# A change to a kernel

A Trainium2 kernel in raw Bass. Each change is traced through the code before it is run; then its result is given, and at the end why.

## The inputs

The reference program's inputs, by name, type and shape:

~~~text
x: float32 [4, 512, 512]
ctx_2048: float32 [4, 512, 512]
L0_ffn_Wr: float32 [512, 8]
L0_ffn_Wg: float32 [8, 512, 512]
L0_ffn_Wu: float32 [8, 512, 512]
L0_ffn_Wd: float32 [8, 512, 512]
~~~

## The kernel

This version passes the check below. Parts that the changes do not touch are left out, as marked.

~~~python
from contextlib import ExitStack
import concourse.bass as bass
from concourse import mybir
F32 = mybir.dt.float32
F32R = mybir.dt.float32r
BF16 = mybir.dt.bfloat16
I32 = mybir.dt.int32
U32 = mybir.dt.uint32
ALU = mybir.AluOpType
ACT = mybir.ActivationFunctionType
AX_X = mybir.AxisListType.X
ds = bass.ds
P = 128
B, S, D = 4, 512, 512
E, F, TOPK = 8, 512, 2
KC = D // P
TB = S // P
NT = B * TB
HB = TB // 2
LN_EPS = 1e-5
FP8_MAX, ACT_EPS, W_EPS = 448.0, 1e-4, 1e-6
CAP = B * S + P
ZROW = E * CAP
NTILE = (TOPK * B * S + E * (P - 1)) // P
NFULL = TOPK * B * S // P
FLIGHT = 8
T_PAR, T_WREADY, T_ROW, T_PAD, T_FREE, T_LAST, T_LOW, T_TILES, T_END = 0, 40, 80, 120, 128, 136, 138, 139, 140
EXP_MASK = 0x7F800000
MIN_NORMAL = 2.0 ** -6
ROUND_AT = 1.5 * 2.0 ** 20
class Chain:
    def __init__(self, eng, sem, per, i, before=0):
        self.eng, self.sem, self.per, self.start, self.n = eng, sem, per, before + i * per, 0
    def add(self, ins):
        ins.then_inc(self.sem, 1)
        self.n += 1
    def sync(self):
        self.eng.wait_ge(self.sem, self.start + self.n)
    def sync_alone(self, wait_alone):
        wait_alone(self.eng, self.sem, self.start + self.n)
    def link(self, ins):
        self.add(ins)
        self.sync()
    def close(self):
        assert self.n == self.per, (self.n, self.per)
def xattn_moe(nc, x, ctx_in, Wr, Wg, Wu, Wd, out):
    with ExitStack() as ctx:
        def sb(name, shape, dt):
            return ctx.enter_context(nc.sbuf_tensor(name, shape, dt))
        def sem(name):
            return ctx.enter_context(nc.semaphore(name))
        x1 = sb("x1", [P, NT, D], F32)
        wsplit = sb("wsplit", [P, 2, 3, 2, KC, F], F32R)
        wraw = sb("wraw", [P, 2, KC, F], F32)
# ... lines 55 to 64 left out
        before = sb("before", [P, P], BF16)
        ones = sb("ones", [P, P], BF16)
        iot = sb("iot", [P, 64], I32)
        alti = sb("alti", [P, E], I32)
        io = sb("io", [P, 64], F32)
        alt = sb("alt", [P, E], F32)
# ... lines 71 to 74 left out
        stats = sb("stats", [P, 2, TB, 6], F32)
        mv = sb("mv", [P, 2, TB, 2], F32)
        sd = sb("sd", [P, 2, TB], F32)
        rstd = sb("rstd", [P, 2, TB], F32)
        nmr = sb("nmr", [P, 2, TB], F32)
        NB = TB * KC
        xmax = sb("xmax", [P, NB], F32)
        xsc = sb("xsc", [P, NB], F32)
        xinv = sb("xinv", [P, NB], F32)
        cmaxp = sb("cmaxp", [P, NB], F32)
        cmax = sb("cmax", [P, NB], F32)
        csc = sb("csc", [P, NB], F32)
        cinv = sb("cinv", [P, NB], F32)
        rl = sb("rl", [P, TB, E], F32)
        rl2 = sb("rl2", [P, TB, E], F32)
        eq = sb("eq", [P, TB, E], F32)
        top = sb("top", [P, 2, TB], F32)
        pick = sb("pick", [P, 2, TB], F32)
        oh = sb("oh", [P, 2, TB, E], F32)
        selb = sb("selb", [P, TB, E], BF16)
        cum = sb("cum", [P, TB + 1, E], BF16)
        place = sb("place", [P, TB, E], F32)
        slot = sb("slot", [P, TB, 2], F32)
        slot_i = sb("slot_i", [P, TB, 2], I32)
        oh_all = sb("oh_all", [P, 2, NT, E], F32)
        slot_all = sb("slot_all", [P, NT, 2], F32)
        lg_all = sb("lg_all", [P, NT, E], F32)
        m_all = sb("m_all", [P, NT], F32)
        yrow_i = sb("yrow_i", [P, NT, 2], I32)
        wmix = sb("wmix", [P, 2, NT], F32)
        count = sb("count", [P, 4, E], F32)
        tabf = sb("tabf", [P, T_END], F32)
        tab = sb("tab", [P, T_END], I32)
        small = sb("small", [P, 6, NT], F32)
        cT = wsplit[:, 1, 0, :, :, :]
        y2 = (y2_even, wraw[:, 1, :, :])
        rows, hid = magx[:, 0, :], magx[:, 1, :]
        sg, yt = magc[:, 0, :], magc[:, 1, :]
        rT, hT = xT[:, 0, :, :, :], xT[:, 1, :, :, :]
        zero = xq[:, 0, :]
        blank = wsplit[:, 0, 2, 1, 0, :].bitcast(F32)
        fetch_buf = (wraw[:, :, :, :].rearrange("p s k f -> p (s k) f"), cxq)
        spare = ctxq[:, :, :].rearrange("p t d -> p (t d)")
        le = spare[:, 0:NTILE * E].rearrange("p (t e) -> p t e", e=E)
        le2 = spare[:, 512:512 + NTILE * E].rearrange("p (t e) -> p t e", e=E)
        over = spare[:, 1024:1024 + E * NT].rearrange("p (e j) -> p e j", j=NT)
        expo = spare[:, 1152:1152 + NT * E].rearrange("p (t e) -> p t e", e=E)
        expo2 = spare[:, 1280:1280 + NT * E].rearrange("p (t e) -> p t e", e=E)
        ohm = spare[:, 1408:1408 + 2 * NT * E].rearrange("p (a e) -> p a e", e=E)
        ps = [ctx.enter_context(nc.psum_tensor(f"ps{i}", [P, 512], F32)) for i in range(8)]
        ps_T, ps_at, ps_small = ps[0:4], ps[4:6], ps[7]
        ps_g, ps_u, ps_y, ps_hT, ps_rT = ps[0], ps[1], ps[4], ps[5], ps[2]
        def logits_needed(b, lo):
            return b + 1 + (lo > 0)
        def turned_in(j):
            return (ps[6], ps_at[0], ps[6], ps_T[3])[j]
        def choice_bank(b, lo):
            return ps_small if b + 1 < B else ps_T[1 + lo // HB]
        grouped = nc.dram_tensor("grouped", [ZROW + P, D], F32, kind="Internal").ap()
        results = nc.dram_tensor("results", [NTILE * P, D], F32, kind="Internal").ap()
        x_rows = x.rearrange("b s d -> (b s) d")
        out_rows = out.rearrange("b s d -> (b s) d")
        weights = (Wg, Wu, Wd)
        x_loaded, ctx_loaded, wr_loaded = sem("x_loaded"), sem("ctx_loaded"), sem("wr_loaded")
        masks_ready, consts_ready, pool_set = sem("masks_ready"), sem("consts_ready"), sem("pool_set")
        dve_const = sem("dve_const")
        ctx_maxed, ctx_max_all, ctx_scaled = sem("ctx_maxed"), sem("ctx_max_all"), sem("ctx_scaled")
        x_scaled, ctx_quant, x_quant = sem("x_scaled"), sem("ctx_quant"), sem("x_quant")
        ln1_var, ln1_sd, ln1_ready, ln1_done = sem("ln1_var"), sem("ln1_sd"), sem("ln1_ready"), sem("ln1_done")
        ctx_magnified, ctx_biased, ctx_rounded, ctx_ready = sem("ctx_magnified"), sem("ctx_biased"), sem("ctx_rounded"), sem("ctx_ready")
        x_biased, x_rounded, xq_ready = sem("x_biased"), sem("x_rounded"), sem("xq_ready")
        cT_formed, cT_high, cT_low = sem("cT_formed"), sem("cT_high"), sem("cT_low")
        xT_formed, xT_high, xT_low = sem("xT_formed"), sem("xT_high"), sem("xT_low")
        attn_done, x1_ready, x1_stats = sem("attn_done"), sem("x1_ready"), sem("x1_stats")
        ln2_var, ln2_sd, ln2_ready, y2_ready = sem("ln2_var"), sem("ln2_sd"), sem("ln2_ready"), sem("y2_ready")
        yT_formed, yT_ready, logits_done = sem("yT_formed"), sem("yT_ready"), sem("logits_done")
        chosen, ranks_done, slots_ready = sem("chosen"), sem("ranks_done"), sem("slots_ready")
        scattered = sem("scattered")
        w_loaded = [sem("w_loaded0"), sem("w_loaded1")]
        w_split, w_ready = sem("w_split"), sem("w_ready")
        counts_done, pads_ready = sem("counts_done"), sem("pads_ready")
        table_ready, zero_ready = sem("table_ready"), sem("zero_ready")
        padded, rows_loaded = sem("padded"), sem("rows_loaded")
        rT_formed, rT_high, rT_low = sem("rT_formed"), sem("rT_high"), sem("rT_low")
        up_done, silu_done, hid_ready = sem("up_done"), sem("silu_done"), sem("hid_ready")
        hT_formed, hT_high, hT_low = sem("hT_formed"), sem("hT_high"), sem("hT_low")
        tiles_done, yt_ready, yt_stored = sem("tiles_done"), sem("yt_ready"), sem("yt_stored")
        exp_in, exp_done, mix_ready = sem("exp_in"), sem("exp_done"), sem("mix_ready")
        fetched_low = sem("fetched_low")
        fetched_high = [sem(f"fetched_high{s}") for s in range(FLIGHT)]
        low_mixed, row_ready, out_stored = sem("low_mixed"), sem("row_ready"), sem("out_stored")
        blank_ready, results_cleared = sem("blank_ready"), sem("results_cleared")
        waited = sem("waited")
        dve_l, dve_q, dve_a = sem("dve_l"), sem("dve_q"), sem("dve_a")
        dve_r, dve_t, dve_m = sem("dve_r"), sem("dve_t"), sem("dve_m")
        def wait_alone(eng, sem_, value):
            eng.wait_ge(sem_, value)
            eng.sem_inc(waited, 1)
        def table_value(eng, column, low, high=NTILE):
            return eng.value_load(tab[0:1, column:column + 1], min_val=low, max_val=high)
        def pad_expert(eng, e):
            pad = eng.value_load(tab[0:1, T_PAD + e:T_PAD + e + 1], min_val=0, max_val=ZROW - P)
            eng.dma_start(grouped[ds(pad, P), :], zero).then_inc(padded, 16)
        block = ctx.enter_context(nc.Block())
        @block.sync
        def _(sp):
            def load_x(b):
                sp.dma_start(x1[:, TB * b:TB * b + TB, :],
                             x_rows[S * b:S * b + S, :].rearrange("(t p) d -> p t d", p=P)).then_inc(x_loaded, 16)
            def load_ctx(b):
                sp.dma_start(ctxq[:, :, :], ctx_in[b].rearrange("(t p) d -> p t d", p=P)).then_inc(ctx_loaded, 16)
            load_ctx(0)
            load_x(0)
            sp.dma_start(wr[:, :, :], Wr.rearrange("(k p) e -> p k e", p=P)).then_inc(wr_loaded, 16)
            for b in range(1, B):
                sp.wait_ge(x_loaded, 16 * b)
                load_x(b)
            for b in range(1, B):
                sp.wait_ge(cT_formed, TB * b)
                load_ctx(b)
                sp.wait_ge(blank_ready, 1)
                part = NTILE // (B - 1)
                sp.dma_start(results[(b - 1) * part * P:b * part * P, :].rearrange("(t p) d -> p t d", p=P),
                             blank.unsqueeze(1).broadcast_to([P, part, D])).then_inc(results_cleared, 16)
            sp.wait_ge(zero_ready, 1)
            sp.dma_start(grouped[ZROW:ZROW + P, :], zero).then_inc(padded, 16)
            sp.wait_ge(pads_ready, 1)
            for e in range(E // 2):
                pad_expert(sp, e)
            sp.wait_ge(padded, 16 * (E + 1))
            sp.wait_ge(table_ready, 1)
            sp.wait_ge(scattered, 16 * 2 * NT)
            def load_rows(t):
                row = sp.value_load(tab[0:1, ds(T_ROW + t, 1)], min_val=0, max_val=ZROW)
                sp.dma_start(rows, grouped[ds(row, P), :]).then_inc(rows_loaded, 16)
            def store_result(t):
                sp.wait_ge(yt_ready, t + 1)
                sp.dma_start(results[ds(t * P, P), :], yt).then_inc(yt_stored, 16)
            load_rows(0)
            sp.wait_ge(rT_formed, 1)
            load_rows(1)
            sp.wait_ge(rT_formed, 2)
            load_rows(2)
            sp.wait_ge(results_cleared, 16 * (B - 1))
            def rows_and_result(t):
                sp.wait_ge(rT_formed, t + 2)
                load_rows(t + 2)
                store_result(t - 1)
            tiles_ = table_value(sp, T_TILES, NFULL)
            with sp.Fori(1, NFULL - 1) as t:
                rows_and_result(t)
            with sp.Fori(NFULL - 1, NTILE - 1) as t:
                with sp.If(t + 1 < tiles_):
                    rows_and_result(t)
            store_result(table_value(sp, T_LAST, NFULL - 2, NTILE - 2))
            store_result(table_value(sp, T_LAST + 1, NFULL - 1, NTILE - 1))
            with sp.Fori(0, NT) as i:
                sp.wait_ge(row_ready, i + 1)
                sp.dma_start(out_rows[ds(i * P, P), :],
                             x1[:, ds(i, 1), :].rearrange("p a d -> p (a d)")).then_inc(out_stored, 16)
            sp.wait_ge(out_stored, 16 * NT)
        @block.gpsimd
        def _(pool):
# ... lines 238 to 241 left out
            nc.gpsimd.iota(alti[:, :], pattern=[[0, E // 2], [-2, 2]], base=1, channel_multiplier=0).then_inc(pool_set, 1)
            pool.wait_ge(pool_set, 5)
            nc.gpsimd.affine_select(out=ident[:, :], in_=ident[:, :], compare_op=ALU.not_equal, fill=1.0,
                                    base=0, pattern=[[-1, P]], channel_multiplier=1).then_inc(masks_ready, 1)
            nc.gpsimd.affine_select(out=before[:, :], in_=before[:, :], compare_op=ALU.is_gt, fill=0.0,
                                    base=0, pattern=[[1, P]], channel_multiplier=-1).then_inc(masks_ready, 1)
            def load_weights(e, m, stage):
                src = weights[m][ds(e, 1)].rearrange("a (k p) f -> p (a k) f", p=P)
                pool.dma_start(wraw[:, stage, :, :], src).then_inc(w_loaded[stage], 16)
            def split_weights(m, slot_, stage, nth, count_before, last):
                wait_alone(pool, w_loaded[stage], 16 * (nth + 1))
                high, low = wsplit[:, slot_, m, 0, :, :], wsplit[:, slot_, m, 1, :, :]
                nc.gpsimd.tensor_scalar(high, wraw[:, stage, :, :], 1.0, 1.0, ALU.mult, ALU.mult).then_inc(w_split, 1)
                pool.wait_ge(w_split, count_before + 1)
                nc.gpsimd.tensor_tensor(low, wraw[:, stage, :, :], high.bitcast(F32),
                                        ALU.subtract).then_inc(w_split if last is None else w_ready, 1)
                if last is None:
                    wait_alone(pool, w_split, count_before + 2)
                else:
                    wait_alone(pool, w_ready, last)
            def ctx_max(b):
                pool.wait_ge(ctx_maxed, b + 1)
                nc.gpsimd.partition_all_reduce(cmax[:, :], cmaxp[:, :], P,
                                               bass.bass_isa.ReduceOp.max).then_inc(ctx_max_all, 1)
            def round_off(b, j, buf, mag, biased, rounded):
                pool.wait_ge(biased, TB * b + j + 1)
                nc.gpsimd.tensor_tensor(buf[:, j, :], buf[:, j, :], mag[:, j % 2, :], ALU.subtract).then_inc(rounded, 1)
            def ctx_bias(b, j):
                pool.wait_ge(ctx_magnified, TB * (b - 1) + j + 1)
                nc.gpsimd.tensor_tensor(ctxq[:, j, :], ctxq[:, j, :], magc[:, j % 2, :], ALU.add).then_inc(ctx_biased, 1)
            def quantisation(b):
                ctx_max(b)
                for j in range(TB):
                    if b > 0:
                        ctx_bias(b, j)
                    round_off(b, j, ctxq, magc, ctx_biased, ctx_rounded)
                for j in range(TB):
                    round_off(b, j, xq, magx, x_biased, x_rounded)
            def scatter(b, lo=0, n=TB):
                pool.wait_ge(slots_ready, b + 1 + (lo > 0))
                for j in range(lo, lo + n):
                    for c in range(2):
                        nc.gpsimd.indirect_dma_start(
                            grouped[:, :], bass.IndirectOffsetOnAxis(ap=slot_i[:, j, c:c + 1], axis=0),
                            y2[b % 2][:, j, :], None).then_inc(scattered, 16)
            load_weights(0, 0, 0)
            quantisation(0)
            split_weights(0, 0, 0, 0, 0, None)
            load_weights(0, 1, 0)
            quantisation(1)
            split_weights(1, 0, 0, 1, 2, None)
            load_weights(0, 2, 0)
            quantisation(2)
            scatter(0)
            quantisation(3)
            scatter(1)
            pool.wait_ge(results_cleared, 16 * (B - 1))
            split_weights(2, 0, 0, 2, 4, 1)
            load_weights(1, 0, 0)
            scatter(2)
            scatter(3, 0, HB)
            scatter(3, HB, HB)
            pool.wait_ge(attn_done, NT)
            split_weights(0, 1, 0, 3, 5, None)
            pool.wait_ge(rows_loaded, 32)
            load_weights(1, 2, 0)
            pool.wait_ge(scattered, 32 * NT)
            load_weights(1, 1, 1)
            split_weights(1, 1, 1, 0, 7, None)
            load_weights(2, 0, 1)
            split_weights(2, 1, 0, 4, 9, 2)
            load_weights(2, 1, 0)
            pool.wait_ge(table_ready, 1)
            def expert(e, slot_, nth0, nth1, before_, first_stage, load_next):
                free = pool.value_load(tab[0:1, ds(T_FREE + e - 2, 1)], min_val=1, max_val=NTILE + 1)
                wait_alone(pool, tiles_done, free)
                a, z = first_stage, 1 - first_stage
                n = [nth0, nth1]
                split_weights(0, slot_, a, n[a], before_, None)
                load_weights(e, 2, a)
                split_weights(1, slot_, z, n[z], before_ + 2, None)
                if load_next:
                    load_weights(e + 1, 0, z)
                split_weights(2, slot_, a, n[a] + 1, before_ + 4, e + 1)
                if load_next:
                    load_weights(e + 1, 1, a)
            with pool.Fori(0, E // 2 - 2) as q:
                expert(2 + 2 * q, 0, 5 + 3 * q, 1 + 3 * q, 10 + 10 * q, 1, True)
                expert(3 + 2 * q, 1, 6 + 3 * q, 3 + 3 * q, 15 + 10 * q, 0, True)
            expert(E - 2, 0, 11, 7, 30, 1, True)
            expert(E - 1, 1, 12, 9, 35, 0, False)
            def fetch(i, which, fetched):
                nc.gpsimd.indirect_dma_start(
                    fetch_buf[i // FLIGHT][:, i % FLIGHT, :], None, results[:, :],
                    bass.IndirectOffsetOnAxis(ap=yrow_i[:, i, which:which + 1], axis=0)).then_inc(fetched, 16)
            pool.wait_ge(mix_ready, 1)
            wait_alone(pool, yt_stored, table_value(pool, T_LOW, NFULL // 2) * 16)
            for i in range(NT):
                fetch(i, 0, fetched_low)
            wait_alone(pool, yt_stored, table_value(pool, T_TILES, NFULL) * 16)
            for i in range(NT):
                pool.wait_ge(low_mixed, i + 1)
                if i >= FLIGHT:
                    pool.wait_ge(row_ready, i - FLIGHT + 1)
                fetch(i, 1, fetched_high[i % FLIGHT])
        @block.scalar
        def _(act):
            def ln1_deviation(b):
                act.wait_ge(ln1_var, b + 1)
                nc.scalar.activation(sd[:, 0, :], mv[:, 0, :, 1], ACT.Sqrt, bias=eps[:, :]).then_inc(ln1_sd, 1)
            def normalise(which, x_tile, j, out_, done):
                nc.scalar.activation(out_[:, j, :], x1[:, x_tile, :], ACT.Identity, bias=nmr[:, which, j:j + 1],
                                     scale=rstd[:, which, j:j + 1]).then_inc(done, 1)
            def ln1(b):
                act.wait_ge(ln1_ready, b + 1)
                if b > 0:
                    act.wait_ge(xT_formed, TB * b)
                for j in range(TB):
                    normalise(0, TB * b + j, j, xq, ln1_done)
            def ln2(b, half):
                act.wait_ge(ln2_ready, 2 * b + half + 1)
                if b >= 2 and half == 0:
                    act.wait_ge(scattered, 32 * TB * (b - 1))
                for j in range(HB * half, HB * half + HB):
                    normalise(1, TB * b + j, j, y2[b % 2], y2_ready)
            def ln2_deviation(b, half):
                act.wait_ge(ln2_var, 2 * b + half + 1)
                nc.scalar.activation(sd[:, 1, HB * half:HB * half + HB], mv[:, 1, HB * half:HB * half + HB, 1],
                                     ACT.Sqrt, bias=eps[:, :]).then_inc(ln2_sd, 1)
            def scale_blocks(b, j, buf, factors, before_, count_before_, after_):
                act.wait_ge(before_, count_before_)
                for k in range(KC):
                    v = buf[:, j, k * P:(k + 1) * P]
                    last = nc.scalar.activation(v, v, ACT.Copy, scale=factors[:, KC * j + k:KC * j + k + 1])
                last.then_inc(after_, 1)
            def quantise_ctx(b, j):
                scale_blocks(b, j, ctxq, cinv, ctx_scaled, b + 1, ctx_quant)
            def quantise_x(b, j):
                scale_blocks(b, j, xq, xinv, x_scaled, b + 1, x_quant)
            def dequantise_ctx(b, j):
                scale_blocks(b, j, ctxq, csc, ctx_rounded, TB * b + j + 1, ctx_ready)
            def dequantise_x(b, j):
                scale_blocks(b, j, xq, xsc, x_rounded, TB * b + j + 1, xq_ready)
            def high_ctx(b):
                for k in range(KC):
                    act.wait_ge(cT_formed, KC * b + k + 1)
                    nc.scalar.activation(cT[:, 0, k, :], ps_T[k][:, :], ACT.Copy).then_inc(cT_high, 1)
            def high_x(b, j):
                act.wait_ge(xT_formed, TB * b + j + 1)
                nc.scalar.activation(xT[:, j, 0, :, :], ps_T[j][:, :].rearrange("p (k c) -> p k c", c=P),
                                     ACT.Copy).then_inc(xT_high, 1)
            def transposed_y2(b, j):
                act.wait_ge(yT_formed, TB * b + j + 1)
                nc.scalar.activation(y2T[:, j % 2, :, :], turned_in(j)[:, :].rearrange("p (k c) -> p k c", c=P),
                                     ACT.Copy).then_inc(yT_ready, 1)
            act.wait_ge(consts_ready, 1)
            nc.scalar.activation(table_pull[:, :], eps[:, :], ACT.Sqrt)
            ln1_deviation(0)
# ... lines 400 to 461 left out
            for j in range(HB, TB):
                transposed_y2(B - 1, j)
            act.wait_ge(pads_ready, 1)
            for e in range(E // 2, E):
                pad_expert(act, e)
            act.wait_ge(exp_in, 1)
            nc.scalar.activation(expo2, expo, ACT.Exp).then_inc(exp_done, 1)
            def high_rows(t):
                act.wait_ge(rT_formed, t + 1)
                nc.scalar.activation(rT[:, 0, :, :], ps_rT[:, :].rearrange("p (k c) -> p k c", c=P),
                                     ACT.Copy).then_inc(rT_high, 1)
            def silu(t):
                act.wait_ge(up_done, 2 * t + 1)
                nc.scalar.activation(sg, ps_g[:, :], ACT.Silu).then_inc(silu_done, 1)
            def high_hid(t):
                act.wait_ge(hT_formed, t + 1)
                nc.scalar.activation(hT[:, 0, :, :], ps_hT[:, :].rearrange("p (k c) -> p k c", c=P),
                                     ACT.Copy).then_inc(hT_high, 1)
            def result(t, first=False):
                act.wait_ge(tiles_done, t + 2)
                if not first:
                    act.wait_ge(yt_stored, 16 * t)
                nc.scalar.activation(yt, ps_y[:, :], ACT.Copy).then_inc(yt_ready, 1)
            high_rows(0)
# ... lines 486 to 492 left out
            def tile(t):
                act.wait_ge(hid_ready, t)
                silu(t)
                high_rows(t + 1)
                result(t - 1)
                high_hid(t)
            tiles_ = table_value(act, T_TILES, NFULL)
            with act.Fori(2, NFULL) as t:
                tile(t)
            with act.Fori(NFULL, NTILE) as t:
                with act.If(t < tiles_):
                    tile(t)
            result(table_value(act, T_LAST + 1, NFULL - 1, NTILE - 1))
        @block.vector
        def _(dve):
            V = nc.vector
# ... lines 509 to 515 left out
            c.add(V.tensor_scalar(rev[:, :], io[:, 0:E], -1.0, float(E), ALU.mult, ALU.add))
            c.add(V.tensor_scalar(cape[:, :], io[:, 0:E], float(CAP), None, ALU.mult))
            c.add(V.memset(small[:, 0, :], 0.0))
            c.close()
            c.sync()
            V.memset(small[:, 1, :], 0.0).then_inc(consts_ready, 1)
            V.memset(blank, 0.0).then_inc(blank_ready, 1)
            def tiles(ap, n=TB):
                return ap.unsqueeze(2).broadcast_to([P, n, E])
            def experts(ap, n=TB):
                return ap.unsqueeze(1).broadcast_to([P, n, E])
            def block_max(out_, buf):
                return V.tensor_reduce(out_[:, :], buf[:, :, :].rearrange("p t (k c) -> p (t k) c", c=P), AX_X, ALU.max,
                                       apply_absolute_value=True)
            def ln_aggregate(c, which, lo, n, var_ready):
                for j in range(lo, lo + n):
                    last = V.bn_aggr(mv[:, which, j, :], stats[:, which, j, :])
                    if j < lo + n - 1:
                        c.add(last)
                last.then_inc(var_ready, 1)
            def ln_scale(c, which, lo, n, ready):
                r_ = rstd[:, which, lo:lo + n]
                c.link(V.reciprocal(r_, sd[:, which, lo:lo + n]))
                V.scalar_tensor_tensor(nmr[:, which, lo:lo + n], mv[:, which, lo:lo + n, 0], -1.0, r_,
                                       ALU.mult, ALU.mult).then_inc(ready, 1)
            def ln2_aggregate(c, b, half):
                dve.wait_ge(x1_stats, TB * b + HB * half + HB)
                ln_aggregate(c, 1, HB * half, HB, ln2_var)
            def ln1_scale(c, b):
                dve.wait_ge(ln1_sd, b + 1)
                ln_scale(c, 0, 0, TB, ln1_ready)
                c.close()
            def ln2_scale(c, b, half):
                dve.wait_ge(ln2_sd, 2 * b + half + 1)
                ln_scale(c, 1, HB * half, HB, ln2_ready)
            def scales(c, maxima, scale, inv, floor, ready):
                c.link(V.tensor_scalar(maxima[:, :], maxima[:, :], floor, None, ALU.max))
                c.add(V.tensor_scalar(scale[:, :], maxima[:, :], 1.0 / FP8_MAX, None, ALU.mult))
                c.link(V.reciprocal(inv[:, :], maxima[:, :]))
                V.tensor_scalar(inv[:, :], inv[:, :], FP8_MAX, None, ALU.mult).then_inc(ready, 1)
            def ln1_stats(c, b):
                dve.wait_ge(x_loaded, 16 * (b + 1))
                for j in range(TB):
                    c.add(V.bn_stats(stats[:, 0, j, :], x1[:, TB * b + j, :]))
                c.sync()
                ln_aggregate(c, 0, 0, TB, ln1_var)
            def ctx_maxima(b):
                dve.wait_ge(ctx_loaded, 16 * (b + 1))
                block_max(cmaxp, ctxq).then_inc(ctx_maxed, 1)
            def x_maxima(c, b):
                dve.wait_ge(ln1_done, TB * (b + 1))
                c.link(block_max(xmax, xq))
            def ctx_scales(c, b):
                dve.wait_ge(ctx_max_all, b + 1)
                scales(c, cmax, csc, cinv, W_EPS, ctx_scaled)
            def to_grid(c, b, j, buf, mag, quantised, rounded, biased):
                v, m = buf[:, j, :], mag[:, j % 2, :]
                dve.wait_ge(quantised, TB * b + j + 1)
                if TB * b + j >= 2:
                    dve.wait_ge(rounded, TB * b + j - 1)
                c.link(V.tensor_scalar(m.bitcast(U32), v.bitcast(U32), EXP_MASK, None, ALU.bitwise_and))
                c.link(V.tensor_scalar(m, m, MIN_NORMAL, ROUND_AT, ALU.max, ALU.mult))
                V.tensor_tensor(v, v, m, ALU.add).then_inc(biased, 1)
            def ctx_magnitude(c, b, j):
                dve.wait_ge(ctx_quant, TB * b + j + 1)
                dve.wait_ge(ctx_rounded, TB * b + j - 1)
                m = magc[:, j % 2, :]
                c.link(V.tensor_scalar(m.bitcast(U32), ctxq[:, j, :].bitcast(U32), EXP_MASK, None, ALU.bitwise_and))
                V.tensor_scalar(m, m, MIN_NORMAL, ROUND_AT, ALU.max, ALU.mult).then_inc(ctx_magnified, 1)
            def ctx_to_grid(c, b, j):
                to_grid(c, b, j, ctxq, magc, ctx_quant, ctx_rounded, ctx_biased)
            def x_to_grid(c, b, j):
                to_grid(c, b, j, xq, magx, x_quant, x_rounded, x_biased)
            NL1, NL2, NQ0, NQ = TB + 3 + 1, 2 + 2, 1 + 3 + 3 + 2 * 2 * TB, 1 + 3 + 3 + 3 * TB
            def low_ctx(b):
                for k in range(KC):
                    dve.wait_ge(cT_high, KC * b + k + 1)
                    V.tensor_tensor(cT[:, 1, k, :], ps_T[k][:, :], cT[:, 0, k, :].bitcast(F32),
                                    ALU.subtract).then_inc(cT_low, 1)
            def low_x(b, j):
                dve.wait_ge(xT_high, TB * b + j + 1)
                V.tensor_tensor(xT[:, j, 1, :, :], ps_T[j][:, :].rearrange("p (k c) -> p k c", c=P),
                                xT[:, j, 0, :, :].bitcast(F32), ALU.subtract).then_inc(xT_low, 1)
            def add_attention(b, j):
                dve.wait_ge(attn_done, TB * b + j + 1)
                V.tensor_tensor(x1[:, TB * b + j, :], ps_at[j % 2][:, :], x1[:, TB * b + j, :],
                                ALU.add).then_inc(x1_ready, 1)
                dve.wait_ge(x1_ready, TB * b + j + 1)
                V.bn_stats(stats[:, 1, j, :], x1[:, TB * b + j, :]).then_inc(x1_stats, 1)
            NR, NR_LAST = 27, 25 + 24
            def choose(r, b, lo, n):
                w = slice(lo, lo + n)
                if lo == 0:
                    r.add(V.tensor_copy(cum[:, 0, :], cum[:, TB, :]))
                dve.wait_ge(logits_done, logits_needed(b, lo))
                r.link(V.tensor_copy(rl[:, w, :], choice_bank(b, lo)[:, lo * E:(lo + n) * E].rearrange("p (t e) -> p t e", e=E)))
                src = rl
                for c in range(2):
                    r.link(V.tensor_reduce(top[:, c, w], src[:, w, :], AX_X, ALU.max))
                    r.link(V.tensor_tensor(eq[:, w, :], src[:, w, :], tiles(top[:, c, w], n), ALU.is_equal))
                    r.link(V.tensor_tensor(eq[:, w, :], eq[:, w, :], experts(rev[:, :], n), ALU.mult))
                    r.link(V.tensor_reduce(pick[:, c, w], eq[:, w, :], AX_X, ALU.max))
                    r.link(V.tensor_tensor(oh[:, c, w, :], experts(rev[:, :], n), tiles(pick[:, c, w], n), ALU.is_equal))
                    if c == 0:
                        r.link(V.scalar_tensor_tensor(rl2[:, w, :], oh[:, 0, w, :], -3.0e38, rl[:, w, :], ALU.mult, ALU.add))
                        src = rl2
                r.link(V.tensor_tensor(selb[:, w, :], oh[:, 0, w, :], oh[:, 1, w, :], ALU.add))
                for j in range(lo, lo + n):
                    last = V.tensor_tensor(cum[:, j + 1, :], cum[:, j, :], selb[:, j, :], ALU.add)
                    if j < lo + n - 1:
                        r.link(last)
                last.then_inc(chosen, 1)
            def give_slots(r, b, lo, n):
                w, wb = slice(lo, lo + n), slice(TB * b + lo, TB * b + lo + n)
                for c in range(2):
                    r.add(V.tensor_copy(oh_all[:, c, wb, :], oh[:, c, w, :]))
                r.add(V.tensor_copy(lg_all[:, wb, :], rl[:, w, :]))
                r.add(V.tensor_copy(m_all[:, wb], top[:, 0, w]))
                dve.wait_ge(ranks_done, b + 1 + (lo > 0))
                r.link(V.tensor_tensor(place[:, w, :], choice_bank(b, lo)[:, (TB + lo) * E:(TB + lo + n) * E].rearrange(
                    "p (t e) -> p t e", e=E), experts(cape[:, :], n), ALU.add))
                for c in range(2):
                    r.link(V.tensor_tensor(eq[:, w, :], oh[:, c, w, :], place[:, w, :], ALU.mult))
                    r.link(V.tensor_reduce(slot[:, w, c], eq[:, w, :], AX_X, ALU.add))
                r.add(V.tensor_copy(slot_all[:, wb, :], slot[:, w, :]))
                if b > 0:
                    dve.wait_ge(scattered, 32 * TB * b)
                V.tensor_copy(slot_i[:, w, :], slot[:, w, :]).then_inc(slots_ready, 1)
            def first_layernorm(b):
                c = Chain(dve, dve_l, NL1, b)
                ln1_stats(c, b)
                return c
            ctx_maxima(0)
            first = first_layernorm(0)
            c = Chain(dve, dve_q, NQ0, 0)
            ctx_scales(c, 0)
            ln1_scale(first, 0)
            ctx_to_grid(c, 0, 0)
            first = first_layernorm(1)
            ctx_to_grid(c, 0, 1)
            x_maxima(c, 0)
            scales(c, xmax, xsc, xinv, ACT_EPS, x_scaled)
            ctx_to_grid(c, 0, 2)
            ctx_to_grid(c, 0, 3)
            ln1_scale(first, 1)
            for j in range(TB):
                x_to_grid(c, 0, j)
            c.close()
            low_ctx(0)
            low_x(0, 0)
            low_x(0, 1)
            second = None
            for b in range(B):
                if b + 2 < B:
                    first = first_layernorm(b + 2)
                if b >= 1:
                    ln2_scale(second, b - 1, 1)
                    second.close()
                    r = Chain(dve, dve_r, NR, b - 1)
                low_x(b, 2)
                low_x(b, 3)
                second = Chain(dve, dve_a, NL2, b)
                if b + 1 < B:
                    c = Chain(dve, dve_q, NQ, b, NQ0)
                    ctx_maxima(b + 1)
                    x_maxima(c, b + 1)
                    ctx_scales(c, b + 1)
                    scales(c, xmax, xsc, xinv, ACT_EPS, x_scaled)
                    ctx_magnitude(c, b + 1, 0)
                    ctx_magnitude(c, b + 1, 1)
                if b + 2 < B:
                    ln1_scale(first, b + 2)
                for j in range(HB):
                    if j == 1 and b >= 1 and b + 1 < B:
                        choose(r, b - 1, 0, TB)
                    if b + 1 < B:
                        ctx_magnitude(c, b + 1, HB + j)
                    add_attention(b, j)
                    if b + 1 < B:
                        x_to_grid(c, b + 1, j)
                ln2_aggregate(second, b, 0)
                for j in range(HB, TB):
                    add_attention(b, j)
                    if b + 1 < B:
                        x_to_grid(c, b + 1, j)
                    if j == HB:
                        ln2_scale(second, b, 0)
                        if b + 1 == B:
                            choose(r, b - 1, 0, TB)
                ln2_aggregate(second, b, 1)
                if b >= 1 and b + 1 < B:
                    give_slots(r, b - 1, 0, TB)
                    r.close()
                if b + 1 < B:
                    c.close()
                    low_ctx(b + 1)
                    low_x(b + 1, 0)
                    low_x(b + 1, 1)
            ln2_scale(second, B - 1, 1)
            second.close()
            give_slots(r, B - 2, 0, TB)
            r.close()
            V.memset(zero, 0.0).then_inc(zero_ready, 1)
            r = Chain(dve, dve_r, NR_LAST, 0, NR * (B - 1))
            choose(r, B - 1, 0, HB)
            give_slots(r, B - 1, 0, HB)
            choose(r, B - 1, HB, HB)
            n_rows, n_tiles, upto, base = (count[:, i, :] for i in range(4))
            t = Chain(dve, dve_t, 33, 0)
            dve.wait_ge(counts_done, 1)
            t.link(V.tensor_copy(n_rows, ps_small[:, 0:E]))
            t.link(V.tensor_tensor(tabf[:, T_PAD:T_PAD + E], n_rows, cape[:, :], ALU.add))
            V.tensor_copy(tab[:, T_PAD:T_PAD + E], tabf[:, T_PAD:T_PAD + E]).then_inc(pads_ready, 1)
            give_slots(r, B - 1, HB, HB)
            r.close()
            t.link(V.tensor_scalar(tabf[:, 0:NT], io[:, 0:NT], float(P), None, ALU.mult))
            t.link(V.tensor_tensor(over, n_rows.unsqueeze(2).broadcast_to([P, E, NT]),
                                   tabf[:, 0:NT].unsqueeze(1).broadcast_to([P, E, NT]), ALU.is_gt))
            t.link(V.tensor_reduce(n_tiles, over, AX_X, ALU.add))
            t.link(V.tensor_copy(upto[:, 0:1], n_tiles[:, 0:1]))
            for e in range(1, E):
                t.link(V.tensor_tensor(upto[:, e:e + 1], upto[:, e - 1:e], n_tiles[:, e:e + 1], ALU.add))
            tcol = io[:, 0:NTILE].unsqueeze(2).broadcast_to([P, NTILE, E])
            t.link(V.tensor_tensor(le, tcol, experts(upto, NTILE), ALU.is_ge))
            t.link(V.tensor_tensor(le2, le, experts(alt[:, :], NTILE), ALU.mult))
# ... lines 741 to 745 left out
            t.link(V.tensor_tensor(rowc, io[:, 0:NTILE], rowc, ALU.subtract))
            t.link(V.tensor_scalar(rowc, rowc, float(P), None, ALU.mult))
            t.link(V.scalar_tensor_tensor(rowc, tabf[:, T_WREADY:T_WREADY + NTILE], float(CAP), rowc, ALU.mult, ALU.add))
            t.link(V.tensor_scalar(tabf[:, T_WREADY:T_WREADY + NTILE], tabf[:, T_WREADY:T_WREADY + NTILE], 1.0, None, ALU.add))
            idle = le[:, :, E - 1]
            t.link(V.tensor_scalar(le2[:, :, 0], rowc, -1.0, float(ZROW), ALU.mult, ALU.add))
            t.link(V.tensor_tensor(le2[:, :, 0], le2[:, :, 0], idle, ALU.mult))
            t.link(V.tensor_tensor(rowc, rowc, le2[:, :, 0], ALU.add))
            t.link(V.tensor_scalar(tabf[:, T_FREE:T_FREE + E], upto, 1.0, None, ALU.add))
            t.link(V.tensor_tensor(tabf[:, T_LAST:T_LAST + 2], upto[:, E - 1:E].broadcast_to([P, 2]), rev[:, E - 2:E],
                                   ALU.subtract))
# ... lines 757 to 760 left out
            t.link(V.tensor_tensor(base, upto, n_tiles, ALU.subtract))
            t.close()
            m = Chain(dve, dve_m, 22, 0)
            m.link(V.scalar_tensor_tensor(base, base, float(P), cape[:, :], ALU.mult, ALU.subtract))
            m.link(V.tensor_tensor(ohm, oh_all[:, :, :, :].rearrange("p a t e -> p (a t) e"), experts(base, 2 * NT), ALU.mult))
            m.link(V.tensor_reduce(small[:, 0:2, :].rearrange("p a t -> p (a t)"), ohm, AX_X, ALU.add))
            m.link(V.tensor_tensor(slot_all[:, :, :], slot_all[:, :, :], small[:, 0:2, :].rearrange("p a t -> p t a"), ALU.add))
# ... lines 768 to 771 left out
            m.link(V.tensor_copy(yrow_i[:, :, :], small[:, 0:2, :].rearrange("p a t -> p t a")))
            V.tensor_tensor(expo, lg_all[:, :, :], m_all[:, :].unsqueeze(2).broadcast_to([P, NT, E]),
                            ALU.subtract).then_inc(exp_in, 1)
            dve.wait_ge(exp_done, 1)
            m.link(V.tensor_reduce(small[:, 2, :], expo2, AX_X, ALU.add))
            m.link(V.reciprocal(small[:, 2, :], small[:, 2, :]))
            m.link(V.tensor_tensor(expo2, expo2, small[:, 2, :].unsqueeze(2).broadcast_to([P, NT, E]), ALU.mult))
            for n in range(2):
                m.link(V.tensor_tensor(expo, expo2, oh_all[:, n, :, :], ALU.mult))
                m.link(V.tensor_reduce(wmix[:, n, :], expo, AX_X, ALU.add))
            m.link(V.tensor_tensor(small[:, 3, :], wmix[:, 0, :], wmix[:, 1, :], ALU.add))
            m.link(V.reciprocal(small[:, 3, :], small[:, 3, :]))
            m.link(V.tensor_tensor(wmix[:, :, :], wmix[:, :, :], small[:, 3, :].unsqueeze(1).broadcast_to([P, 2, NT]),
                                   ALU.mult))
            m.link(V.tensor_scalar(small[:, 5, :], first_low, -1.0, 1.0, ALU.mult, ALU.add))
# ... lines 787 to 789 left out
            V.tensor_tensor(wmix[:, 1, :], small[:, 2, :], small[:, 3, :], ALU.add).then_inc(mix_ready, 1)
            m.close()
            def low_rows(t):
                dve.wait_ge(rT_high, t + 1)
                V.tensor_tensor(rT[:, 1, :, :], ps_rT[:, :].rearrange("p (k c) -> p k c", c=P),
                                rT[:, 0, :, :].bitcast(F32), ALU.subtract).then_inc(rT_low, 1)
            def gate(t):
                dve.wait_ge(up_done, 2 * t + 2)
                dve.wait_ge(silu_done, t + 1)
                V.tensor_tensor(hid, ps_u[:, :], sg, ALU.mult).then_inc(hid_ready, 1)
            def low_hid(t):
                dve.wait_ge(hT_high, t + 1)
                V.tensor_tensor(hT[:, 1, :, :], ps_hT[:, :].rearrange("p (k c) -> p k c", c=P),
                                hT[:, 0, :, :].bitcast(F32), ALU.subtract).then_inc(hT_low, 1)
# ... lines 804 to 807 left out
            def tile(t):
                gate(t)
                low_rows(t + 1)
                low_hid(t)
# ... lines 812 to 817 left out
            def mix(buf, i, s, which, done):
                xi = x1[:, ds(i, 1), :].rearrange("p a d -> p (a d)")
                V.scalar_tensor_tensor(xi, buf[:, ds(s, 1), :].rearrange("p a d -> p (a d)"), wmix[:, which, ds(i, 1)],
                                       xi, ALU.mult, ALU.add).then_inc(done, 1)
            dve.wait_ge(mix_ready, 1)
            dve.wait_ge(fetched_low, 16 * NT)
            for g, buf in enumerate(fetch_buf):
                with dve.Fori(0, FLIGHT) as s:
                    mix(buf, s + g * FLIGHT, s, 0, low_mixed)
            dve.wait_ge(low_mixed, NT)
            for g, buf in enumerate(fetch_buf):
                for s in range(FLIGHT):
# ... lines 830 to 832 left out
        def _(pe):
            def turn_ctx(b):
                for k in range(KC):
                    pe.wait_ge(ctx_ready, TB * (b + 1))
                    if b > 0:
                        pe.wait_ge(xT_low, TB * b)
                    for j in range(TB):
                        last = nc.tensor.transpose(ps_T[k][:, j * P:(j + 1) * P], ctxq[:, j, k * P:(k + 1) * P],
                                                   ident[:, :])
                    last.then_inc(cT_formed, 1)
            def turn_x(b, j):
                pe.wait_ge(xq_ready, TB * b + j + 1)
                pe.wait_ge(cT_low, KC * b + j + 1)
                for k in range(KC):
                    last = nc.tensor.transpose(ps_T[j][:, k * P:(k + 1) * P], xq[:, j, k * P:(k + 1) * P],
                                               ident[:, :])
                last.then_inc(xT_formed, 1)
            def attention(b, j):
                if TB * b + j >= 2:
                    pe.wait_ge(x1_ready, TB * b + j - 1)
                pe.wait_ge(xT_low, TB * b + j + 1)
                n = 0
                for k in range(KC):
                    for xp, cp in ((0, 0), (0, 1), (1, 0)):
                        last = nc.tensor.matmul(ps_at[j % 2][:, :], xT[:, j, xp, k, :], cT[:, cp, k, :],
                                                start=(n == 0), stop=(n == 3 * KC - 1))
                        n += 1
                last.then_inc(attn_done, 1)
            def router(b, half):
                first, second_ = HB * half, HB * half + 1
                for j in (first, second_):
                    pe.wait_ge(y2_ready, TB * b + j + 1)
                    for k in range(KC):
                        last = nc.tensor.transpose(turned_in(j)[:, k * P:(k + 1) * P], y2[b % 2][:, j, k * P:(k + 1) * P],
                                                   ident[:, :])
                    last.then_inc(yT_formed, 1)
                for j in (first, second_):
                    pe.wait_ge(yT_ready, TB * b + j + 1)
                    for k in range(KC):
                        last = nc.tensor.matmul(choice_bank(b, HB * half)[:, j * E:(j + 1) * E], y2T[:, j % 2, k, :], wr[:, k, :],
                                                start=(k == 0), stop=(k == KC - 1))
                if half == 1 or b + 1 == B:
                    last.then_inc(logits_done, 1)
            def ranks(b, lo, n):
                pe.wait_ge(chosen, b + 1 + (lo > 0))
                to = choice_bank(b, lo)[:, (TB + lo) * E:(TB + lo + n) * E]
                nc.tensor.matmul(to, before[:, :], selb[:, lo:lo + n, :].rearrange("p t e -> p (t e)"),
                                 start=True, stop=False)
                nc.tensor.matmul(to, ones[:, :], cum[:, lo:lo + n, :].rearrange("p t e -> p (t e)"),
                                 start=False, stop=True).then_inc(ranks_done, 1)
            pe.wait_ge(masks_ready, 2)
            pe.wait_ge(wr_loaded, 16)
            turn_ctx(0)
            for j in range(TB):
                turn_x(0, j)
            for b in range(B):
                attention(b, 0)
                attention(b, 1)
                if b >= 1:
                    pe.wait_ge(xT_low, TB * (b + 1))
                    router(b - 1, 1)
                attention(b, 2)
                attention(b, 3)
                if b >= 1:
                    ranks(b - 1, 0, TB)
                if b + 1 < B:
                    turn_ctx(b + 1)
                    for j in range(TB - 1):
                        turn_x(b + 1, j)
                    if b >= 1:
                        pe.wait_ge(slots_ready, b)
                pe.wait_ge(x1_ready, TB * b + 3)
                router(b, 0)
                if b + 1 < B:
                    turn_x(b + 1, TB - 1)
            router(B - 1, 1)
            ranks(B - 1, 0, HB)
            pe.wait_ge(chosen, B + 1)
            nc.tensor.matmul(ps_small[:, 0:E], ones[:, :], cum[:, TB, :], start=True, stop=True).then_inc(counts_done, 1)
            ranks(B - 1, HB, HB)
            def turn_rows(t):
                pe.wait_ge(rows_loaded, 16 * (t + 1))
                for k in range(KC):
                    last = nc.tensor.transpose(ps_rT[:, k * P:(k + 1) * P], rows[:, k * P:(k + 1) * P], ident[:, :])
                return last
            def expert_of(t):
                return pe.value_load(tab[0:1, ds(T_PAR + t, 1)], min_val=0, max_val=1)
# ... lines 920 to 932 left out
            def down(t, first=False):
                slot_ = expert_of(t)
                pe.wait_ge(hT_low, t + 1)
                if not first:
                    pe.wait_ge(yt_ready, t)
                n = 0
                for k in range(KC):
                    for hp, wp in ((0, 0), (0, 1), (1, 0)):
                        last = nc.tensor.matmul(ps_y[:, :], hT[:, hp, k, :], wsplit[:, ds(slot_, 1), 2, wp, k, :],
                                                start=(n == 0), stop=(n == 3 * KC - 1))
                        n += 1
                last.then_inc(tiles_done, 1)
            def turn_hid(t):
                pe.wait_ge(hid_ready, t + 1)
                for k in range(KC):
                    last = nc.tensor.transpose(ps_hT[:, k * P:(k + 1) * P], hid[:, k * P:(k + 1) * P], ident[:, :])
                last.then_inc(hT_formed, 1)
# ... lines 950 to 960 left out
            def tile(t):
                gate_up(t)
                turn_rows(t + 1).then_inc(rT_formed, 1)
                down(t - 1)
                turn_hid(t)
# ... lines 966 to 972 left out
_INS = ['x', 'ctx_2048', 'L0_ffn_Wr', 'L0_ffn_Wg', 'L0_ffn_Wu', 'L0_ffn_Wd']
_OUTS = [((4, 512, 512), 'float32')]
def kernel(**inputs):
# ... lines 976 to 981 left out
    for name in _INS:
        a = _np.ascontiguousarray(inputs[name])
        arrays[f"in_{name}_dram"] = a
        args.append(nc.dram_tensor(f"in_{name}_dram", a.shape, _mybir.dt.from_np(a.dtype), kind="ExternalInput").ap())
    for i, (shape, dtype) in enumerate(_OUTS):
        dt = _mybir.dt.from_np(_np.dtype(dtype))
        args.append(nc.dram_tensor(f"out_{i}_dram", shape, dt, kind="ExternalOutput").ap())
# ... lines 989 to 992 left out
~~~

## The check

Each version is built for the chip and then run in the instruction-level simulator with its race detector on. The run must end, and the outputs must be finite and agree with the reference within bounds. A version can fail by a data race, a semaphore race, a deadlock, NaN or inf, wrong values, a read of memory that it has not written, or a refusal by the build. The simulator fills memory that was never written with NaN and refuses most reads of bytes that still belong to an earlier tile.

## Change 1, to the kernel above

~~~diff
--- before.py
+++ after.py
@@ -95,7 +95,7 @@
         cum = sb("cum", [P, TB + 1, E], BF16)
         place = sb("place", [P, TB, E], F32)
         slot = sb("slot", [P, TB, 2], F32)
-        slot_i = sb("slot_i", [P, TB, 2], I32)
+        slot_i = sb("slot_i", [P, 2, TB, 2], I32)
         oh_all = sb("oh_all", [P, 2, NT, E], F32)
         slot_all = sb("slot_all", [P, NT, 2], F32)
         lg_all = sb("lg_all", [P, NT, E], F32)
@@ -149,7 +149,7 @@
         ln2_var, ln2_sd, ln2_ready, y2_ready = sem("ln2_var"), sem("ln2_sd"), sem("ln2_ready"), sem("y2_ready")
         yT_formed, yT_ready, logits_done = sem("yT_formed"), sem("yT_ready"), sem("logits_done")
         chosen, ranks_done, slots_ready = sem("chosen"), sem("ranks_done"), sem("slots_ready")
-        scattered = sem("scattered")
+        scattered = (sem("scattered_even"), sem("scattered_odd"))
         w_loaded = [sem("w_loaded0"), sem("w_loaded1")]
         w_split, w_ready = sem("w_split"), sem("w_ready")
         counts_done, pads_ready = sem("counts_done"), sem("pads_ready")
@@ -203,7 +203,8 @@
                 pad_expert(sp, e)
             sp.wait_ge(padded, 16 * (E + 1))
             sp.wait_ge(table_ready, 1)
-            sp.wait_ge(scattered, 16 * 2 * NT)
+            sp.wait_ge(scattered[0], 16 * NT)
+            sp.wait_ge(scattered[1], 16 * NT)
             def load_rows(t):
                 row = sp.value_load(tab[0:1, ds(T_ROW + t, 1)], min_val=0, max_val=ZROW)
                 sp.dma_start(rows, grouped[ds(row, P), :]).then_inc(rows_loaded, 16)
@@ -282,8 +283,8 @@
                 for j in range(lo, lo + n):
                     for c in range(2):
                         nc.gpsimd.indirect_dma_start(
-                            grouped[:, :], bass.IndirectOffsetOnAxis(ap=slot_i[:, j, c:c + 1], axis=0),
-                            y2[b % 2][:, j, :], None).then_inc(scattered, 16)
+                            grouped[:, :], bass.IndirectOffsetOnAxis(ap=slot_i[:, b % 2, j, c:c + 1], axis=0),
+                            y2[b % 2][:, j, :], None).then_inc(scattered[b % 2], 16)
             load_weights(0, 0, 0)
             quantisation(0)
             split_weights(0, 0, 0, 0, 0, None)
@@ -305,7 +306,7 @@
             split_weights(0, 1, 0, 3, 5, None)
             pool.wait_ge(rows_loaded, 32)
             load_weights(1, 2, 0)
-            pool.wait_ge(scattered, 32 * NT)
+            pool.wait_ge(scattered[1], 16 * NT)
             load_weights(1, 1, 1)
             split_weights(1, 1, 1, 0, 7, None)
             load_weights(2, 0, 1)
@@ -361,7 +362,7 @@
             def ln2(b, half):
                 act.wait_ge(ln2_ready, 2 * b + half + 1)
                 if b >= 2 and half == 0:
-                    act.wait_ge(scattered, 32 * TB * (b - 1))
+                    act.wait_ge(scattered[b % 2], 32 * TB * (b // 2))
                 for j in range(HB * half, HB * half + HB):
                     normalise(1, TB * b + j, j, y2[b % 2], y2_ready)
             def ln2_deviation(b, half):
@@ -638,9 +639,9 @@
                     r.link(V.tensor_tensor(eq[:, w, :], oh[:, c, w, :], place[:, w, :], ALU.mult))
                     r.link(V.tensor_reduce(slot[:, w, c], eq[:, w, :], AX_X, ALU.add))
                 r.add(V.tensor_copy(slot_all[:, wb, :], slot[:, w, :]))
-                if b > 0:
-                    dve.wait_ge(scattered, 32 * TB * b)
-                V.tensor_copy(slot_i[:, w, :], slot[:, w, :]).then_inc(slots_ready, 1)
+                if b >= 2:
+                    dve.wait_ge(scattered[b % 2], 32 * TB * (b // 2))
+                V.tensor_copy(slot_i[:, b % 2, w, :], slot[:, w, :]).then_inc(slots_ready, 1)
             def first_layernorm(b):
                 c = Chain(dve, dve_l, NL1, b)
                 ln1_stats(c, b)
@@ -694,14 +695,19 @@
                     if b + 1 < B:
                         x_to_grid(c, b + 1, j)
                 ln2_aggregate(second, b, 0)
+                if b + 1 == B:
+                    ln2_scale(second, b, 0)
+                    choose(r, b - 1, 0, TB)
                 for j in range(HB, TB):
                     add_attention(b, j)
                     if b + 1 < B:
                         x_to_grid(c, b + 1, j)
                     if j == HB:
-                        ln2_scale(second, b, 0)
-                        if b + 1 == B:
-                            choose(r, b - 1, 0, TB)
+                        if b + 1 < B:
+                            ln2_scale(second, b, 0)
+                        else:
+                            give_slots(r, b - 1, 0, TB)
+                            r.close()
                 ln2_aggregate(second, b, 1)
                 if b >= 1 and b + 1 < B:
                     give_slots(r, b - 1, 0, TB)
@@ -713,8 +719,6 @@
                     low_x(b + 1, 1)
             ln2_scale(second, B - 1, 1)
             second.close()
-            give_slots(r, B - 2, 0, TB)
-            r.close()
             V.memset(zero, 0.0).then_inc(zero_ready, 1)
             r = Chain(dve, dve_r, NR_LAST, 0, NR * (B - 1))
             choose(r, B - 1, 0, HB)
@@ -892,8 +896,10 @@
                     pe.wait_ge(xT_low, TB * (b + 1))
                     router(b - 1, 1)
                 attention(b, 2)
+                if b + 1 == B:
+                    ranks(b - 1, 0, TB)
                 attention(b, 3)
-                if b >= 1:
+                if b >= 1 and b + 1 < B:
                     ranks(b - 1, 0, TB)
                 if b + 1 < B:
                     turn_ctx(b + 1)
~~~

### Trace

1. Hunks in order.
 - `slot_i` goes from [P, TB, 2] to [P, 2, TB, 2] (32 to 64 bytes per partition).
 - `scattered` becomes a pair of semaphores, even and odd batch.
 - SP waits for 16*NT on each instead of 512 on one.
 - `scatter` reads `slot_i[:, b % 2, j, c:c+1]` and increments `scattered[b % 2]`.
 - Pool waits `scattered[1]` >= 16*NT before `load_weights(1, 1, 1)`.
 - ACT `ln2` waits `scattered[b % 2]` >= 32*TB*(b//2).
 - `give_slots` waits only for b >= 2, on the same parity, and writes `slot_i[:, b % 2, w, :]`.
 - DVE, b=3: `ln2_scale(3,0)` and `choose(2)` move before `add_attention(3,2)`; `give_slots(2)` moves between `add_attention(3,2)` and `add_attention(3,3)`; its copy after the loop goes.
 - PE, b=3: `ranks(2)` moves before `attention(3,3)`.

2. Counts. A batch issues TB*2 = 8 scatters, 8*16 = 128. Even batches 0 and 2 give 256 on `scattered[0]`; batches 1 and 3 (3 in two halves of 64) give 256 on `scattered[1]`. 16*NT = 256, so both SP waits are reachable and mean every scatter has landed. For b=2 and b=3, 32*4*1 = 128 is exactly the previous batch of that parity.

3. Can a 128 be met by mixed increments? The Trainium skill's DMA page warns that two DMAs in flight on one semaphore can fill each other's counts. On `scattered[0]`, scatter(2) needs `slots_ready` 3, which DVE posts only after its own wait for 128. On `scattered[1]`, scatter(3, 0, HB) needs `slots_ready` 4, posted after the first `give_slots(3)` waited for 128. So only the first eight transfers can make 128. The second half of batch 3 repeats the wait for 128, already met. ACT's `ln2(2,0)` and `ln2(3,0)` precede the logits, and so the scatters, of their own batch. Closed.

4. Overwriting `slot_i`. b=0 writes half 0 and b=1 writes half 1 with no wait, neither half having an earlier reader. b=2 rewrites half 0 after scatter(0) landed; b=3 rewrites half 1 after scatter(1) landed. The second half of b=3 writes columns 2:4 of half 1 while scatter(3, 0, HB) reads columns 0:2: disjoint. Source and destination are both [P, n, 2], and the offset stays [P, 1]. Every element scatter reads is written under the same parity index before its `slots_ready`.

5. What did the removed wait at b=1 protect besides `slot_i`? `place`, `slot` and `oh` are DVE buffers no DMA reads. `y2` has its own ACT wait: `ln2(2)` waits for scatter(0) and `ln2(3)` for scatter(1), the last readers of those buffers. Router transposes of the old `y2` precede the logits that produced those slots. Nothing else hung on it.

6. Pool's weaker wait. `load_weights(1, 1, 1)` writes `wraw[:, 1]`, which is `y2[1]`, read, of the scatters, by the odd ones only; `scattered[1]` >= 256 covers them. Even scatters read `y2_even`, another buffer. Besides, `rows_loaded` >= 32 just before it comes from SP after both its waits. Closed.

7. Deadlock, b=3. DVE: `add_attention(3,0)`, `(3,1)`, aggregate (`ln2_var` 7), `ln2_scale` waits `ln2_sd` 7, `choose(2)` waits `logits_done` 3. PE: attention(3,0), (3,1), then `router(2,1)`, which gives the third increment. It needs `xT_low` 16 (posted by `low_x(3,3)` at the top of b=3), `y2_ready` 12 (`ln2_scale(2,1)`, also at the top) and `yT_ready` from ACT. None needs `add_attention(3,2)`.

8. The ACT order for these batches is in left-out lines. Could ACT sit on something that now comes later? Only results of `add_attention(3,2)` onward follow `choose(2)` now: `x1_ready` 15, then `router(3,0)` and `yT_formed` 13. ACT's printed wait on that path is `transposed_y2(3,0)`, which needs `yT_formed` 13 and hence `yT_ready` 12 and `ln2(3,0)` first, so it cannot precede the turns of batch 2. `ln2_var` 8 came after `choose(2)` before the change as well, so ACT in a passing kernel could not need it earlier. The relative order of `ln2_scale(3,0)` and `choose(2)` is kept. Closed from the printed waits.

9. Continuing: PE attention(3,2) waits `x1_ready` 13, from `add_attention(3,0)`. `ranks(2)` waits `chosen` 3, from `choose(2)`. DVE `add_attention(3,2)` waits `attn_done` 15, issued before ranks. `give_slots(2)` waits `ranks_done` 3, whose matmuls need nothing further from DVE, and `scattered[0]` 128; Pool issues scatter(0) before `quantisation(3)`. attention(3,3) waits `x1_ready` 14, already posted; `add_attention(3,3)` follows. PE then waits `x1_ready` 15, which is `add_attention(3,2)`. No cycle.

10. PSUM. `choice_bank(2, 0)` is ps[7]. `ranks(2)` writes it after `chosen` 3, so after the `rl` copy linked in `choose`. `give_slots(2)` reads after `ranks_done`. The later counts matmul into ps[7] waits `chosen` 5, which DVE posts after `give_slots(2)`. attention(3,3) writes ps[5] after `x1_ready` 14. `router(3,0)` turns j=1 into ps[4] only after `x1_ready` 15. `start=True` in ranks clears bits, not data, by the Trainium skill's PSUM page, and the logits are complete and copied by then.

11. Chains. `second` keeps the order add, link, add, link = 4. `r` for index 2 is opened at the top of b=3, gets the same 27 increments from choose and give, and closes before the NR_LAST chain starts. `add_attention` and `ln2_scale` use other semaphores. `choose(3, 0)` still rewrites `cum`, `selb`, `oh` and `rl` after `give_slots(2)` waited for `ranks_done` 3 and linked its reads.

12. Space and names. 32 bytes more SBUF per partition and one more semaphore, with roughly a hundred declared; the SBUF total cannot be formed. Any unseen use of the old `scattered` cannot be judged; all printed uses are converted.

13. Weighing: no fault appeared. The riskiest new access is the unguarded write of half 1 at b=1, which has no earlier reader, and the rewrite of half 0 at b=2, which is closed by `dve.wait_ge(scattered[b % 2], 32 * TB * (b // 2))`. The riskiest order is `choose(2)` before `add_attention(3,2)`, closed by `router(2,1)` standing before `attention(3,2)` on PE. The forecast is a pass.

Verdict before the run: it passes the check (chance of passing: 88 in 100).

### Result

The version passed the check.

## Why change 1 passed

A near version failed with a semaphore race:

~~~text
SemaphoreRace: Pool (I-490) increments semaphore 143:scattered from 128 to 144 and is not ordered after Activation (I-1406)'s wait for it >= 128, which can be met by Pool (I-439) (incremented it to 16), Pool (I-442) (incremented it to 32), Pool (I-445) (incremented it to 48), Pool (I-448) (incremented it to 64), Pool (I-451) (incremented it to 80), Pool (I-454) (incremented it to 96), Pool (I-457) (incremented it to 112), Pool (I-460) (incremented it to 128) and also by Pool (I-442) (incremented it to 32), Pool (I-445) (incremented it to 48), Pool (I-448) (incremented it to 64), Pool (I-451) (incremented it to 80), Pool (I-454) (incremented it to 96), Pool (I-457) (incremented it to 112), Po [cut]
~~~

From that version to this one (the hunks that bear on the fault; 2 others are left out):

~~~diff
--- before.py
+++ after.py
@@ -150,5 +150,5 @@
         yT_formed, yT_ready, logits_done = sem("yT_formed"), sem("yT_ready"), sem("logits_done")
         chosen, ranks_done, slots_ready = sem("chosen"), sem("ranks_done"), sem("slots_ready")
-        scattered = sem("scattered")
+        scattered = (sem("scattered_even"), sem("scattered_odd"))
         w_loaded = [sem("w_loaded0"), sem("w_loaded1")]
         w_split, w_ready = sem("w_split"), sem("w_ready")
@@ -284,5 +285,5 @@
                         nc.gpsimd.indirect_dma_start(
                             grouped[:, :], bass.IndirectOffsetOnAxis(ap=slot_i[:, b % 2, j, c:c + 1], axis=0),
-                            y2[b % 2][:, j, :], None).then_inc(scattered, 16)
+                            y2[b % 2][:, j, :], None).then_inc(scattered[b % 2], 16)
             load_weights(0, 0, 0)
             quantisation(0)
@@ -362,5 +363,5 @@
                 act.wait_ge(ln2_ready, 2 * b + half + 1)
                 if b >= 2 and half == 0:
-                    act.wait_ge(scattered, 32 * TB * (b - 1))
+                    act.wait_ge(scattered[b % 2], 32 * TB * (b // 2))
                 for j in range(HB * half, HB * half + HB):
                     normalise(1, TB * b + j, j, y2[b % 2], y2_ready)
@@ -640,5 +641,5 @@
                 r.add(V.tensor_copy(slot_all[:, wb, :], slot[:, w, :]))
                 if b >= 2:
-                    dve.wait_ge(scattered, 32 * TB * (b - 1))
+                    dve.wait_ge(scattered[b % 2], 32 * TB * (b // 2))
                 V.tensor_copy(slot_i[:, b % 2, w, :], slot[:, w, :]).then_inc(slots_ready, 1)
             def first_layernorm(b):
~~~

The place most likely to break is the wait for batch 0's scatters, once `slot_i` has two halves. DVE no longer waits before `slots_ready` of batch 1, so eight scatters of batch 1 can be in flight beside eight of batch 0.

The near version counted both on one `scattered`. The message says Activation's wait for 128 can be met by I-439 to I-460, or by a set without I-439. I-490, the increment to 144, is likely the first scatter of batch 1.

The deciding rule comes from the message, and the DMA skill page agrees: transfers in flight that share a semaphore can fill each other's count.

Here `.then_inc(scattered[b % 2], 16)` separates the batches. On `scattered[0]`, 8 * 16 = 128 can come only from batch 0, because scatter(2) needs `slots_ready` 3. DVE posts that after `dve.wait_ge(scattered[b % 2], 32 * TB * (b // 2))`, and ACT's `ln2(2, 0)` also precedes it through the logits. Batches 1 and 3 repeat this on `scattered[1]`.

The earlier kernel kept a single semaphore safe with `dve.wait_ge(scattered, 32 * TB * b)` for every b > 0. Early reuse of `y2` on a chip in the near version: not run.

The trace in hindsight. The forecast was right. Step 3 decided it: it asked whether mixed increments can make 128 and closed that through `slots_ready` 3 and 4 and the position of `ln2` before its own batch's logits. Recounted: 128 per batch, 256 per semaphore, 27 increments for `r`, 4 for `second`. Step 5's "Nothing else hung on it" is too wide: in the kernel before, the wait at b=1 also kept batch 1's increments out of the count of 128, as the near version shows; with the pair of semaphores step 3 covers this. Step 8 rested in part on ACT's left-out lines; the pass settles that order for the simulator. Step 12 could not form the SBUF total, and step 6 took `y2_even` as a separate buffer although its declaration is not printed; the pass shows no conflict there.

To carry over. When a buffer behind DMAs is doubled and the wait that kept one batch in flight goes, check that each partial count waited for on their semaphore can be met by only one set of increments, for instance with one semaphore per half.
